# A change to a kernel

A Trainium2 kernel in raw Bass. Each change is traced through the code before it is run; then its result is given, and at the end why.

## The inputs

From the reference program:

~~~python
kernel_name = 'mk_gnn_preln_d4_gnn_r16_1fc772'
~~~

The reference program's inputs, by name, type and shape:

~~~text
x: float32 [6250, 128]
src: int32 [206250]
dst: int32 [206250]
edge_attr_64: float32 [206250, 64]
edge_type_8: int32 [206250]
edge_type_9: int32 [206250]
edge_weight: float32 [206250]
edge_weight1: float32 [206250, 1]
L0_gnn_weight: float32 [8, 128, 128]
L0_gnn_gate_weight: float32 [8, 128, 1]
L1_gnn_We1: float32 [64, 128]
L1_gnn_be1: float32 [128]
L1_gnn_We2: float32 [128, 128]
L1_gnn_be2: float32 [128]
L1_gnn_Wt: float32 [1, 128]
L1_gnn_bt: float32 [128]
L1_gnn_Wn1: float32 [256, 128]
L1_gnn_bn1: float32 [128]
L1_gnn_Wn2: float32 [128, 128]
L1_gnn_bn2: float32 [128]
L2_gnn_W_msg: float32 [128, 128]
L2_gnn_b_msg: float32 [128]
L2_gnn_edge_embed: float32 [9, 128]
L2_gnn_W_ih: float32 [384, 128]
L2_gnn_W_hh: float32 [384, 128]
L2_gnn_b_ih: float32 [384]
L2_gnn_b_hh: float32 [384]
L3_gnn_W1: float32 [128, 128]
L3_gnn_b1: float32 [128]
L3_gnn_W2: float32 [128, 128]
L3_gnn_b2: float32 [128]
L3_gnn_W3: float32 [128, 128]
L3_gnn_b3: float32 [128]
~~~

## The kernel

This version passes the check below. Parts that the changes do not touch are left out, as marked.

~~~python
import concourse.bass as bass
from concourse import mybir
from contextlib import ExitStack
F32 = mybir.dt.float32
I32 = mybir.dt.int32
ALU = mybir.AluOpType
ACT = mybir.ActivationFunctionType
AXX = mybir.AxisListType.X
P = 128
N = 6250
E = 206250
D = 128
NT = -(-N // P)
NP = NT * P
J = 4
CH = J * P
NB = 4
ROUNDS = -(-E // (CH * NB))
NC = ROUNDS * NB
EP = NC * CH
COLS = EP // P
W = 64
ACCW = NP + W
R = 8
NTYPE = 9
TP = 16
# ... lines 27 to 33 left out
HALF = 256
# ... lines 35 to 37 left out
PAIRS = 4
BANKS = 4
PIECES = 7
PT = NT // PIECES
# ... lines 42 to 44 left out
BANK = 512
LIMIT = 256
def bass_gnn(nc, A):
    root = ExitStack()
    with root:
# ... lines 50 to 58 left out
        def sbuf(stack, name, shape, dt=F32):
            return stack.enter_context(nc.sbuf_tensor(name, shape, dt))
        def psum(stack, name, shape=(P, BANK), dt=F32):
            return stack.enter_context(nc.psum_tensor(name, list(shape), dt))
        x = sbuf(root, "x", [P, NT, D])
        type_mem = sbuf(root, "type_mem", [P, ACCW])
        typeT = type_mem[0:TP, :]
# ... lines 66 to 82 left out
        meta = sbuf(edge_scope, "meta", [1, NC, 2], I32)
        iota_w = sbuf(edge_scope, "iota_w", [P, W])
        over = sbuf(edge_scope, "over", [P, 1])
        neg_w = sbuf(edge_scope, "neg_w", [P, NP // W + 2])
# ... lines 87 to 89 left out
        def norm_sems(st, tag):
            return {n: sem(st, f"{tag}_{n}") for n in
                    ("summed", "mean", "centered", "squared", "reduced", "var", "std", "rstd", "relu", "h")}
        def piece(k):
            return slice(k * PT, (k + 1) * PT)
        def norm_vector(dve, s, h, extra_scale=None):
            nc.vector.tensor_reduce(mean[:, :], x[:, :, :], AXX, ALU.add).then_inc(s["summed"], 1)
            dve.wait_ge(s["summed"], 1)
            nc.vector.tensor_scalar(mean[:, :], mean[:, :], 1.0 / D, None, ALU.mult).then_inc(s["mean"], 1)
            dve.wait_ge(s["mean"], 1)
            for k in range(PIECES):
                nc.vector.tensor_tensor(h[:, piece(k), :], x[:, piece(k), :],
                                        mean[:, piece(k)].unsqueeze(2).to_broadcast([P, PT, D]),
                                        ALU.subtract).then_inc(s["centered"], 1)
            for k in range(PIECES):
                dve.wait_ge(s["squared"], k + 1)
                nc.vector.tensor_reduce(ssq[:, piece(k)], square[:, k % 2, :, :], AXX, ALU.add).then_inc(s["reduced"], 1)
            dve.wait_ge(s["reduced"], PIECES)
            nc.vector.tensor_scalar(var[:, :], ssq[:, :], 1.0 / D, EPS, ALU.mult, ALU.add).then_inc(s["var"], 1)
# ... lines 109 to 111 left out
            if extra_scale is not None:
                nc.vector.tensor_tensor(rstd[:, :], rstd[:, :], extra_scale[:, :], ALU.mult).then_inc(s["rstd"], 1)
                dve.wait_ge(s["rstd"], 2)
            for k in range(PIECES):
                dve.wait_ge(s["relu"], k + 1)
                nc.vector.tensor_tensor(h[:, piece(k), :], h[:, piece(k), :],
                                        rstd[:, piece(k)].unsqueeze(2).to_broadcast([P, PT, D]),
                                        ALU.mult).then_inc(s["h"], 1)
        def norm_scalar(act, s, h):
            for k in range(PIECES + 1):
                if k < PIECES:
                    act.wait_ge(s["centered"], k + 1)
                    if k >= 2:
                        act.wait_ge(s["reduced"], k - 1)
                    nc.scalar.activation(square[:, k % 2, :, :], h[:, piece(k), :], ACT.Square).then_inc(s["squared"], 1)
                if k >= 1:
                    act.wait_ge(s["squared"], k)
                    nc.scalar.activation(h[:, piece(k - 1), :], h[:, piece(k - 1), :], ACT.Relu).then_inc(s["relu"], 1)
            act.wait_ge(s["var"], 1)
            nc.scalar.activation(std[:, :], var[:, :], ACT.Sqrt).then_inc(s["std"], 1)
        def window_products(rows, onehot, win, counts, onehot_b):
            for j in range(J):
                last = nc.tensor.matmul(win[:, 0:W], rows[:, j, :], onehot[:, j, :],
                                        start=(j == 0), stop=(j == J - 1))
            for j in range(J if counts is not None else 0):
                last = nc.tensor.matmul(win[0:TP, W:2 * W], counts[:, j, :], onehot_b[:, j, :],
                                        start=(j == 0), stop=(j == J - 1))
            return last
# ... lines 140 to 151 stand in the diff
                onehot[:, :, :], dst_rel[:, bass.ds(c * J, J)].unsqueeze(2).to_broadcast([P, J, W]),
                neg_w[:, bass.ds(w, 1)], iota_w[:, :].unsqueeze(1).to_broadcast([P, J, W]),
                ALU.add, ALU.is_equal)
        def weigh(c, onehot, weight):
            return nc.vector.tensor_tensor(onehot[:, :, :], onehot[:, :, :],
                                           weight[:, bass.ds(c * J, J)].unsqueeze(2)
                                           .to_broadcast([P, J, W]), ALU.mult)
        def open_window(s, c, onehot):
            one_hot(c, 0, onehot).then_inc(s["onehot"], 1)
        def open_weighted_window(s, c, onehot, weight):
            for j in range(J):
                last = nc.vector.tensor_scalar(onehot[:, j, :], iota_w[:, :], dst_rel[:, bass.ds(c * J + j, 1)],
                                               weight[:, bass.ds(c * J + j, 1)], ALU.is_equal, ALU.mult)
            last.then_inc(s["onehot"], 1)
        def high_halves(onehot):
            return onehot.bitcast(BF16).rearrange("p j (w k) -> p j w k", k=2)[:, :, :, 1]
        def add_window(at, win, counts):
            if counts:
                nc.vector.tensor_tensor(typeT[:, bass.ds(at, W)], typeT[:, bass.ds(at, W)],
                                        win[0:TP, W:2 * W], ALU.add)
            return nc.vector.tensor_tensor(acc[:, bass.ds(at, W)], acc[:, bass.ds(at, W)],
                                           win[:, 0:W], ALU.add)
        def close_window(dve, s, q, first, c, least, span, onehot, win, weight=None, counts=False):
            dve.wait_ge(s["added"], c + 1)
            dve.wait_ge(s["window"], c + 1)
            add_window(least, win, counts).then_inc(s["added"], 1)
            with dve.If(span > W - 1):
                dve.reg_mov(first, least)
                with dve.Fori(1, (span >> 6) + 1) as w:
                    n = dve.snap(q, min_val=0, max_val=1 << 24)
                    made = one_hot(c, w, onehot)
                    made.then_inc(s["x_made"], 1)
                    dve.wait_ge(s["x_made"], n + 1)
                    if weight is not None:
                        weigh(c, onehot, weight).then_inc(s["x_weighed"], 1)
                        dve.wait_ge(s["x_weighed"], n + 1)
                    dve.reg_add(first, first, W)
                    dve.sem_inc(s["x_onehot"], 1)
                    dve.wait_ge(s["x_window"], n + 1)
                    at = dve.snap(first, min_val=0, max_val=NP)
                    add_window(at, win, counts).then_inc(s["x_added"], 1)
                    dve.wait_ge(s["x_added"], n + 1)
                    dve.reg_add(q, q, 1)
            dve.sem_inc(s["chunk_done"], 1)
        WINDOW_SEMS = ("onehot", "added", "window", "cleared", "chunk_done", "begun",
                       "x_onehot", "x_window", "x_made", "x_weighed", "x_added")
        rows_in = [root.enter_context(nc.semaphore(f"rows_in{b}")) for b in range(NB)]
# ... lines 199 to 207 left out
        def window_meta(eng, regs, first_chunk):
            eng.load(regs, meta[0:1, bass.ds(first_chunk, len(regs) // 2), :].rearrange("a c k -> a (c k)"))
            v = [eng.snap(r, min_val=0, max_val=NP - 1) for r in regs]
            return v[0::2], v[1::2]
        def load_flag(eng, s, reg):
            eng.sem_inc(s["begun"], 1)
            eng.load([reg], more[0:1, 0:1])
            return eng.snap(reg, min_val=0, max_val=1)
        with ExitStack() as l0:
# ... lines 217 to 225 left out
            with ExitStack() as st:
                dst_rows = sbuf(st, "dst_rows", [ROUNDS, NB * J, P], I32)
                rel = sbuf(st, "rel", [P, COLS], I32)
                later = type_mem[0:ROUNDS, 0:NB * CH].bitcast(I32)
                repeats = type_mem[0:ROUNDS, NB * CH:2 * NB * CH]
# ... lines 231 to 262 left out
                def _(sp):
# ... lines 264 to 269 left out
                    span = NB * CH
                    full = (E - LIMIT) // span
                    sp.wait_ge(s_far, 1)
                    sp.dma_start(later[0:full, :], flat_dst[LIMIT:LIMIT + full * span]
                                 .rearrange("(p e) -> p e", e=span)).then_inc(s_later, 16)
                    sp.dma_start(later[full:full + 1, 0:E - LIMIT - full * span],
                                 flat_dst[LIMIT + full * span:E].unsqueeze(0)).then_inc(s_later, 16)
# ... lines 277 to 280 left out
                    sp.dma_start(meta[:, :, :], A["meta"].unsqueeze(0)).then_inc(s_meta_in, 16)
                    sp.dma_start(record[:, :, 2, :], A["meta"].rearrange("(r b) k -> r (b k)", b=NB)
                                 .unsqueeze(0)).then_inc(s_meta_in, 16)
                    sp.dma_start(both, A["meta"].unsqueeze(0).to_broadcast([P, NC, 2])).then_inc(s_base_in, 16)
# ... lines 285 to 289 left out
                    for k, rows in enumerate((tiles_lo, tiles_hi)):
                        sp.dma_start(rows[:, :], A["tiles"][k:k + 1, :].to_broadcast([GROUNDS, COLS])).then_inc(s_tile_in, 16)
# ... lines 292 to 294 left out
                    sp.dma_start(record[:, 0:GROUNDS, 0:2, :], A["groups"].rearrange("(r a) b -> r a b", a=2)
                                 .unsqueeze(0)).then_inc(s_g_in, 16)
# ... lines 297 to 308 left out
                def _(pool):
# ... lines 310 to 313 left out
                    pool.affine_select(out=ident[:, :], in_=ident[:, :], compare_op=ALU.not_equal, fill=1.0,
                                       base=0, pattern=[[-1, P]], channel_multiplier=1).then_inc(s_id, 1)
# ... lines 316 to 339 left out
                def _(dve):
# ... lines 341 to 352 left out
                    nc.vector.scalar_tensor_tensor(idx8[:, :], src_idx[:, :], float(R), rel[:, :],
                                                   ALU.mult, ALU.add).then_inc(s_ready, 1)
# ... lines 355 to 363 left out
                    nc.vector.scalar_tensor_tensor(keys[:, :, 0], part_b[:, :], float(P), part_a[:, :],
                                                   ALU.mult, ALU.add).then_inc(s_parts, 1)
# ... lines 366 to 369 left out
                    nc.vector.scalar_tensor_tensor(keys[:, :, 1], part_a[:, :], float(GD), part_b[:, :],
                                                   ALU.mult, ALU.add).then_inc(s_parts, 1)
                    dve.wait_ge(s_tile_in, 32)
                    dve.wait_ge(s_id, 13)
                    for k in range(GPR):
# ... lines 375 to 377 left out
                        nc.vector.scalar_tensor_tensor(hit[:, :], tiles_lo[:, :], edge_hi[:, k:k + 1], hit[:, :],
                                                       ALU.is_le, ALU.mult).then_inc(s_hit, 1)
                        dve.wait_ge(s_hit, 4 * k + 2)
                        for to, weight_of in ((glast, up), (gfirst, down)):
                            nc.vector.tensor_tensor(scratch_t[:, :], hit[:, :], weight_of[:, :], ALU.mult).then_inc(s_hit, 1)
# ... lines 383 to 385 left out
                    nc.vector.tensor_scalar(gfirst[:, :], gfirst[:, :], -1.0, float(COLS), ALU.mult, ALU.add).then_inc(s_parts, 1)
# ... lines 387 to 402 left out
            with ExitStack() as st:
# ... lines 404 to 416 left out
                def _(dve):
                    norm_vector(dve, s, h)
                    for t in steps:
# ... lines 420 to 422 left out
                        for k in range(2):
                            last = nc.vector.tensor_tensor(
# ... lines 425 to 481 left out
            def group_vector(dve, s, r, t, g, k, first, more_tiles, key, lo_hot, hi_hot):
# ... lines 483 to 486 left out
                for j in range(PAIRS):
                    last = make_high(key[:, half, j, :], hi_hot[:, half * PAIRS + j, :])
# ... lines 489 to 516 left out
            def load_record(eng, regs, o, groups=True):
                at = 0 if groups else 2
# ... lines 519 to 523 left out
            with ExitStack() as st:
                rows = sbuf(st, "e0_rows", [P, NB, J, D])
                staged = sbuf(st, "e0_staged", [P, 2, NB * J], I32)
                onehot = sbuf(st, "e0_onehot", [P, 2, J, W])
# ... lines 528 to 532 left out
                win = psum(st, "e0_win")
# ... lines 534 to 538 left out
                base = gathers()
# ... lines 540 to 572 left out
                def _(pe):
# ... lines 574 to 579 left out
                    def one_round(o, groups):
                        _, more_tiles, _, span = load_record(pe, regs, o, groups)
# ... lines 582 to 595 left out
                def _(dve):
                    q = dve.alloc_register("e0_dve_q")
                    first = dve.alloc_register("e0_dve_first")
# ... lines 599 to 605 left out
                    dve.sem_inc(s["added"], 1)
                    dve.sem_inc(s["made"], 2)
                    dve.sem_inc(s["chunk_done"], NB)
                    def one_round(o, groups, last=False):
                        gfirst, more_tiles, least, span = load_record(dve, regs, o, groups)
# ... lines 611 to 746 left out
        wn1b = sbuf(w_l1, "wn1b", [P, D])
        wn2 = sbuf(w_l1, "wn2", [P, D])
        we1 = sbuf(w_l1, "we1", [2 * EC, D])
        we2 = sbuf(w_l1, "we2", [P, D])
        cols1 = sbuf(w_l1, "cols1", [P, 4])
        bn1_row = sbuf(w_l1, "bn1_row", [P, D])
        bn2_row = sbuf(w_l1, "bn2_row", [TP, D])
        with ExitStack() as st:
# ... lines 755 to 765 left out
            def _(sp):
                sp.dma_start(wn1a[:, :], A["wn1"][0:D, :]).then_inc(s_w, 16)
                sp.dma_start(wn1b[:, :], A["wn1"][D:2 * D, :]).then_inc(s_w, 16)
# ... lines 769 to 771 left out
                sp.dma_start(we2[:, :], A["we2"]).then_inc(s_w, 16)
                sp.dma_start(bn1_row[:, :], A["bn1"].unsqueeze(0).to_broadcast([P, D])).then_inc(s_w, 16)
                sp.dma_start(bn2_row[:, :], A["bn2"].unsqueeze(0).to_broadcast([TP, D])).then_inc(s_w, 16)
                with nc.allow_non_contiguous_dma(reason="four columns of biases, once"):
                    for k, name in enumerate(("be1", "be2", "wt", "bt")):
                        sp.dma_start(cols1[:, k:k + 1], A[name].unsqueeze(1)).then_inc(s_w2, 16)
# ... lines 778 to 783 left out
            def _(pe):
                for q in range(QUADS):
                    if q >= 2:
                        pe.wait_ge(s_relu, q - 1)
                    for i, t in enumerate(quad(q)):
                        last = nc.tensor.transpose(pT[:, q % 2, i * P:(i + 1) * P],
                                                   acc[:, t * P:(t + 1) * P], ident[:, :])
                    last.then_inc(s_T, 1)
                pe.wait_ge(s["h"], PIECES)
                pe.wait_ge(s_w, 128)
                for q in range(QUADS + 1):
                    if q < QUADS:
                        if q >= 2:
                            pe.wait_ge(s_hT, q - 1)
                        for i, t in enumerate(quad(q)):
                            last = nc.tensor.transpose(pU[:, q % 2, i * P:(i + 1) * P], h[:, t, :], ident[:, :])
                        last.then_inc(s_U, 1)
                    if q >= 1:
# ... lines 802 to 805 left out
                        for i, t in enumerate(quad(u)):
                            last = nc.tensor.matmul(pO[:, u % 2, i * D:(i + 1) * D],
                                                    hT[:, u % 2, i * P:(i + 1) * P], wn1a[:, :],
                                                    start=True, stop=True)
                        last.then_inc(s_prod, 1)
            @block.scalar
            def _(act):
                for q in range(QUADS):
# ... lines 814 to 817 left out
                    nc.scalar.activation(relu_sum[:, q % 2, 0:n, :],
                                         pT[:, q % 2, 0:n * D].rearrange("p (t d) -> p t d", d=D),
                                         ACT.Relu).then_inc(s_relu, 1)
# ... lines 821 to 828 left out
            def _(dve):
                for q in range(QUADS):
                    tiles = slice(quad(q)[0], quad(q)[-1] + 1)
                    dve.wait_ge(s_relu, q + 1)
                    nc.vector.tensor_tensor(x[:, tiles, :], x[:, tiles, :], relu_sum[:, q % 2, 0:len(quad(q)), :],
                                            ALU.add).then_inc(s_x, 1)
                dve.wait_ge(s_x, QUADS)
                norm_vector(dve, s, h)
                dve.wait_ge(s["h"], PIECES)
                nc.vector.tensor_tensor(x[:, :, :], x[:, :, :], h[:, :, :], ALU.add).then_inc(s_xh, 1)
                dve.wait_ge(s_xh, 1)
                for q in range(QUADS):
                    n = len(quad(q))
                    tiles = slice(quad(q)[0], quad(q)[-1] + 1)
                    dve.wait_ge(s_prod, q + 1)
                    nc.vector.tensor_tensor(h[:, tiles, :], pO[:, q % 2, 0:n * D].rearrange("p (t d) -> p t d", d=D),
                                            bn1_row[:, :].unsqueeze(1).to_broadcast([P, n, D]),
                                            ALU.add).then_inc(s_out, 1)
        with ExitStack() as st:
            type_f = sbuf(st, "type_f", [P, COLS])
# ... lines 849 to 865 stand in the diff
            s = {n: sem(st, f"e1_{n}") for n in WINDOW_SEMS +
                 ("types", "p1", "hid", "p2", "tw", "ef", "p3", "z", "msg", "type_in")}
            index_in, edges_in, times_in = (
                [sem(st, f"e1_{n}{k}") for k in range(2)] for n in ("index_in", "edges_in", "times_in"))
# ... lines 870 to 890 stand in the diff
                return b // NB % 2, (c - b % SPR) * (16 // SPR) + 16
            @block.sync
            def _(sp):
                def load(half, r):
                    sp.dma_start(staged[:, half, :], src_idx[:, bass.ds(r * (NB * J), NB * J)]).then_inc(index_in[half], 16)
                    sp.dma_start(edge_in[:, half, :, :], A["edge_T"][bass.ds(r * NB, NB), :, :]
                                 .rearrange("(q a) k e -> (a k) q e", a=2)).then_inc(edges_in[half], 16)
                    sp.dma_start(time_in[:, half, :, :].rearrange("p b e -> p (b e)"),
                                 A["time_rows"].rearrange("(r b) e -> r (b e)", b=NB)[bass.ds(r, 1), :]
                                 .to_broadcast([P, NB * CH])).then_inc(times_in[half], 16)
                def reload(half, r):
                    for b in range(NB):
                        sp.wait_ge(rows_in[b], base + 16 * J * (r - 1))
                    sp.sem_inc(s["begun"], 1)
                    sp.wait_ge(s["p1"], (r - 1) * NB)
                    sp.wait_ge(s["tw"], (r - 1) * NB)
                    sp.sem_inc(s["begun"], 1)
                    load(half, r)
                load(0, 0)
# ... lines 910 to 912 left out
                with sp.Fori(1, (ROUNDS - 1) // 2) as o:
# ... lines 914 to 916 left out
            def _(pool):
                def one_round(half, r, before, first):
                    pool.wait_ge(index_in[half], 16 * before + 16)
                    for b in range(NB):
                        if not first:
                            pool.wait_ge(s["z"], r * NB + b - (NB - 1))
                        pool.sem_inc(s["begun"], 1)
                        for j in range(J):
                            pool.indirect_dma_start(
                                rows[:, b, j, :], None, A["table1"],
                                bass.IndirectOffsetOnAxis(ap=staged[:, half, b * J + j:b * J + j + 1], axis=0),
                            ).then_inc(rows_in[b], 16)
                one_round(0, 0, 0, True)
                with pool.Fori(0, (ROUNDS - 1) // 2) as o:
                    one_round(1, 2 * o + 1, o, False)
                    one_round(0, 2 * o + 2, o + 1, False)
            @block.tensor
            def _(pe):
                q = pe.alloc_register("e1_pe_q")
                regs = [pe.alloc_register(f"e1_pe_m{k}") for k in range(2 * SPR)]
                pe.reg_mov(q, 0)
                spans = []
                def load_meta(first):
                    spans[:] = window_meta(pe, regs, first)[1]
# ... lines 941 to 1004 stand in the diff
                first = dve.alloc_register("e1_dve_first")
                regs = [dve.alloc_register(f"e1_dve_m{k}") for k in range(2 * SPR)]
                nc.vector.memset(acc[:, :], 0.0).then_inc(s["cleared"], 1)
                nc.vector.memset(typeT[:, :], 0.0).then_inc(s["cleared"], 1)
                dve.wait_ge(s["type_in"], 16)
                nc.vector.tensor_scalar(type_f[:, :], type_i[:, :], 0.0, float(NTYPE - 1),
                                        ALU.max, ALU.min).then_inc(s["cleared"], 1)
                dve.wait_ge(s["cleared"], 3)
                dve.reg_mov(q, 0)
                dve.sem_inc(s["added"], 1)
                m = []
# ... lines 1016 to 1051 stand in the diff
            s = norm_sems(st, "n2")
            s_O, s_x, s_D, s_deg, s_root = (sem(st, f"n2_{n}") for n in ("O", "x", "D", "deg", "root"))
            st.callback(clear_semaphores)
            block = st.enter_context(nc.Block())
            @block.tensor
            def _(pe):
                for t in range(NT):
                    nc.tensor.matmul(pD[:, t:t + 1], typeT[:, t * P:(t + 1) * P], ones[0:TP, 0:1],
                                     start=True, stop=True).then_inc(s_D, 1)
                for q in range(QUADS):
                    if q >= 2:
                        pe.wait_ge(s_x, q - 1)
                    for i, t in enumerate(quad(q)):
                        to = pO[:, q % 2, i * D:(i + 1) * D]
                        nc.tensor.matmul(to, acc[:, t * P:(t + 1) * P], wn2[:, :], start=True, stop=False)
                        last = nc.tensor.matmul(to, typeT[:, t * P:(t + 1) * P], bn2_row[:, :], start=False, stop=True)
                    last.then_inc(s_O, 1)
            @block.vector
            def _(dve):
                dve.wait_ge(s_D, NT)
                nc.vector.tensor_scalar(dinv[:, :], pD[:, 0:NT], 1.0, 1.0, ALU.add, ALU.max).then_inc(s_deg, 1)
                for q in range(QUADS):
# ... lines 1074 to 1076 left out
                    nc.vector.tensor_tensor(x[:, tiles, :], x[:, tiles, :],
                                            pO[:, q % 2, 0:n * D].rearrange("p (t d) -> p t d", d=D),
                                            ALU.add).then_inc(s_x, 1)
# ... lines 1080 to 1091 left out
        def split_scalar(act, s, parts, source, at, size, count, gap):
            dst = [parts[k][:, bass.ds(at, size), :] for k in range(3)]
            nc.scalar.activation(dst[0], source, ACT.Copy).then_inc(s["part"], 1)
            act.wait_ge(s["rest"], 2 * count + 1)
            nc.scalar.activation(dst[1], gap, ACT.Copy).then_inc(s["part"], 1)
            act.wait_ge(s["rest"], 2 * count + 2)
            nc.scalar.activation(dst[2], gap, ACT.Copy).then_inc(s["part"], 1)
        def split_vector(dve, s, parts, source, at, size, count, gap):
            dve.wait_ge(s["part"], 3 * count + 1)
            nc.vector.tensor_tensor(gap, source, parts[0][:, bass.ds(at, size), :], ALU.subtract).then_inc(s["rest"], 1)
            dve.wait_ge(s["part"], 3 * count + 2)
            nc.vector.tensor_tensor(gap, gap, parts[1][:, bass.ds(at, size), :], ALU.subtract).then_inc(s["rest"], 1)
# ... lines 1104 to 1176 left out
        def product(pe, s, above, loaded, ring, digit_ring, parts, sums, c, k, tiles, self_loops):
            width = tiles * P
            def tile_products(block, i, t, start=False, stop=False):
                if tiles == NCH // P:
                    counts, to = block[:, :, i, :], sums[:, k, :].rearrange("p (h d) -> p h d", d=HALF)
                else:
                    counts, to = block[:, 0, i, 0:width], sums[:, k, 0:width]
                for part in range(3):
                    last = nc.tensor.matmul(to, parts[part][:, bass.ds(t, 1), :], counts,
# ... lines 1186 to 1188 left out
            for j in range(PIECES):
                pe.wait_ge(loaded[j], c * 16 + 16)
                if j == PIECES - 1:
                    with pe.If(above > 0):
                        with pe.Fori(1, PLANES) as plane:
                            with pe.Fori(0, PIECES) as m:
                                n = (c * (PLANES - 1) + plane - 1) * PIECES + m
                                pe.wait_ge(s["d_loaded"], n * 16 + 16)
                                for i in range(PT):
                                    last = tile_products(digit_ring, i, m * PT + i)
                                last.then_inc(s["d_used"], 1)
                for i in range(PT):
                    t = j * PT + i
                    last = tile_products(ring[:, j, :, :, :], i, t, t == 0, t == NT - 1)
                last.then_inc(s["used"], 1)
# ... lines 1204 to 1208 left out
        with ExitStack() as l2:
            parts = [sbuf(l2, f"parts2{k}", [P, NT, D], BF16)[:, :, :] for k in range(3)]
            split_all("split2", parts)
            with ExitStack() as st:
# ... lines 1213 to 1246 left out
                def _(pool):
                    pool.dma_start(wmsg[:, :], A["wmsgT"]).then_inc(weights_in[0], 16)
                    pool.dma_start(emb[:, :], A["emb"]).then_inc(weights_in[0], 16)
                    pool.dma_start(bmsg[:, :], A["bmsg"].unsqueeze(0).to_broadcast([TP, D])).then_inc(weights_in[0], 16)
                    pool.dma_start(wih[:, :], A["wihT"]).then_inc(weights_in[0], 16)
                    pool.dma_start(whh[:, :], A["whhT"]).then_inc(weights_in[0], 16)
                    pool.dma_start(bih[:, :], A["bih"].unsqueeze(0).to_broadcast([P, 3 * D])).then_inc(weights_in[0], 16)
                    pool.dma_start(bhh[:, :], A["bhh"].unsqueeze(0).to_broadcast([P, 3 * D])).then_inc(weights_in[0], 16)
                @block.tensor
                def _(pe):
                    above = product_setup(pe, s)
                    pe.wait_ge(weights_in[0], 112)
                    def step(c, k, tiles, before):
                        if tiles:
                            product(pe, s, above, loaded, ring, digit_ring, parts, sums, c, k, tiles, False)
                        if not before:
                            return
                        u = c - 1
                        width = before * P
                        cols = bass.ds(u * NCH, width)
                        pe.wait_ge(s["out"], u + 3)
                        pe.wait_ge(s["held"], u + 1)
                        nc.tensor.matmul(pM[:, 0:width], wmsg[:, :], agg[:, (k + 1) % 2, 0:width], start=True, stop=False)
                        nc.tensor.matmul(pM[:, 0:width], emb[:, :], typeT[:, cols], start=False, stop=True)
                        for i in range(before):
                            last = nc.tensor.transpose(pT[:, i * P:(i + 1) * P],
                                                       held[:, (k + 1) % 2, i, :], ident[:, :])
                        last.then_inc(s["MT"], 1)
                        pe.wait_ge(s["mh"], u + 1)
                        for i in range(before):
                            tile = slice(i * P, (i + 1) * P)
                            to = pR[:, i // 2, (i % 2) * 2 * D:(i % 2 + 1) * 2 * D]
                            nc.tensor.matmul(to, mT[:, tile], wih[:, G2], start=True, stop=False)
                            nc.tensor.matmul(to, hT[:, tile], whh[:, G2], start=False, stop=True)
                            to = pN[:, i // 2, (i % 2) * 2 * D:(i % 2) * 2 * D + D]
                            nc.tensor.matmul(to, mT[:, tile], wih[:, G1], start=True, stop=True)
                            to = pN[:, i // 2, (i % 2) * 2 * D + D:(i % 2 + 1) * 2 * D]
                            last = nc.tensor.matmul(to, hT[:, tile], whh[:, G1], start=True, stop=True)
                        last.then_inc(s["gates"], 1)
# ... lines 1286 to 1288 left out
                def _(act):
                    act.sem_inc(s["out"], 2)
                    def step(c, k, tiles, before):
                        if before:
                            u = c - 1
                            width = before * P
                            act.wait_ge(s["MT"], u + 1)
                            nc.scalar.activation(mT[:, 0:width], pM[:, 0:width], ACT.Copy)
                            nc.scalar.activation(hT[:, 0:width], pT[:, 0:width], ACT.Copy).then_inc(s["mh"], 1)
                            act.wait_ge(s["rz_in"], u + 1)
                            nc.scalar.activation(rz[:, 0:before, :], rz[:, 0:before, :], ACT.Sigmoid).then_inc(s["rz"], 1)
                            act.wait_ge(s["pre"], u + 1)
                            nc.scalar.activation(new[:, 0:before, :], pre[:, 0:before, :], ACT.Tanh).then_inc(s["new"], 1)
                            act.wait_ge(s["x"], u + 1)
                        if tiles:
                            act.wait_ge(s["used"], c * PIECES + 2 * PIECES)
                            nc.scalar.activation(agg[:, k, 0:tiles * P], sums[:, k, 0:tiles * P],
                                                 ACT.Copy).then_inc(s["out"], 1)
                    run_chunks(step)(act)
                @block.vector
                def _(dve):
# ... lines 1310 to 1313 left out
                    def step(c, k, tiles, before):
                        if before:
                            gru(c - 1, before)
                        if tiles:
                            nc.vector.tensor_copy(held[:, k, 0:tiles, :],
                                                  h[:, bass.ds(c * 4, tiles), :]).then_inc(s["held"], 1)
                    def gru(u, before):
                        dve.wait_ge(s["gates"], u + 1)
                        b = slice(0, before)
                        def add_bias(to, bank, part, row):
                            for i in range(0, before, 2):
                                n = min(2, before - i)
                                pair = bank[:, i // 2, 0:n * 2 * D].rearrange("p (i g) -> p i g", i=n)[:, :, part]
                                last = nc.vector.tensor_tensor(
# ... lines 1328 to 1339 left out
                        at = bass.ds(u * 4, before)
# ... lines 1341 to 1363 left out
        for conv in range(3):
            last_conv = conv == 2
            with ExitStack() as st:
# ... lines 1367 to 1399 left out
                def _(pe):
                    above = product_setup(pe, s)
                    pe.wait_ge(weights_in[0], w_base + 32)
                    def step(c, k, tiles, before):
                        if tiles:
                            product(pe, s, above, loaded, ring, digit_ring, now, sums, c, k, tiles, True)
                        if before:
                            pe.wait_ge(s["out"], c + 2)
                            for i in range(before):
                                last = nc.tensor.matmul(pO[:, i * P:(i + 1) * P],
                                                        agg[:, (k + 1) % 2, i * P:(i + 1) * P], w[:, :],
                                                        start=True, stop=True)
                            last.then_inc(s["O"], 1)
                    run_chunks(step)(pe)
                @block.scalar
                def _(act):
                    act.sem_inc(s["out"], 2)
                    def step(c, k, tiles, before):
                        if before:
                            u = c - 1
                            act.wait_ge(s["y"], u + 1)
                            if not last_conv:
                                for i in range(before):
                                    last = nc.scalar.activation(y[:, i, :], y[:, i, :], ACT.Relu,
                                                                scale=dinv[:, bass.ds(u * 4 + i, 1)])
                                last.then_inc(s["h"], 1)
                                act.wait_ge(s["h"], u + 1)
                                split_scalar(act, s, then, y[:, 0:before, :], u * 4, before, u, gap[:, 0:before, :])
                                act.wait_ge(s["part"], 3 * u + 3)
                        if tiles:
                            act.wait_ge(s["used"], c * PIECES + 2 * PIECES)
                            nc.scalar.activation(agg[:, k, 0:tiles * P], sums[:, k, 0:tiles * P],
                                                 ACT.Copy).then_inc(s["out"], 1)
                    run_chunks(step)(act)
                @block.vector
                def _(dve):
                    dve.wait_ge(weights_in[0], w_base + 32)
                    def step(c, k, tiles, before):
                        if not before:
                            return
                        u = c - 1
                        dve.wait_ge(s["O"], u + 1)
                        for i in range(before):
                            last = nc.vector.scalar_tensor_tensor(y[:, i, :], pO[:, i * P:(i + 1) * P],
                                                                  dinv[:, bass.ds(u * 4 + i, 1)], bias[:, :],
                                                                  ALU.mult, ALU.add)
                        last.then_inc(s["y"], 1)
                        if last_conv:
                            dve.wait_ge(s["y"], u + 1)
                            at = bass.ds(u * 4, before)
                            nc.vector.tensor_tensor(x[:, at, :], x[:, at, :], y[:, 0:before, :], ALU.add).then_inc(s["x"], 1)
                            dve.wait_ge(s["x"], u + 1)
                        else:
                            dve.wait_ge(s["h"], u + 1)
                            split_vector(dve, s, then, y[:, 0:before, :], u * 4, before, u, gap[:, 0:before, :])
                            dve.wait_ge(s["part"], 3 * u + 3)
# ... lines 1456 to 1504 left out
~~~

## The check

Each version is built for the chip and then run in the instruction-level simulator with its race detector on. The run must end, and the outputs must be finite and agree with the reference within bounds. A version can fail by a data race, a semaphore race, a deadlock, NaN or inf, wrong values, a read of memory that it has not written, or a refusal by the build. The simulator fills memory that was never written with NaN and refuses most reads of bytes that still belong to an earlier tile.

## Change 1, to the kernel above

~~~diff
--- before.py
+++ after.py
@@ -140,12 +140,14 @@
         def window_tensor(pe, s, c, rows, onehot, win, counts=None, onehot_b=None):
             pe.wait_ge(s["onehot"], c + 1)
             window_products(rows, onehot, win, counts, onehot_b).then_inc(s["window"], 1)
-        def more_windows_tensor(pe, s, q, span, rows, onehot, win, counts=None, onehot_b=None):
+        def more_windows_tensor(pe, s, q, span, rows, onehot, win, counts=None, onehot_b=None, drained=False):
             with pe.If(span > W - 1):
                 with pe.Fori(0, span >> 6):
                     n = pe.snap(q, min_val=0, max_val=1 << 24)
                     pe.wait_ge(s["x_onehot"], n + 1)
                     window_products(rows, onehot, win, counts, onehot_b).then_inc(s["x_window"], 1)
+                    if drained:
+                        pe.wait_ge(s["x_added"], n + 1)
                     pe.reg_add(q, q, 1)
         def one_hot(c, w, onehot):
             return nc.vector.scalar_tensor_tensor(
@@ -849,17 +851,17 @@
             type_i = sbuf(st, "type_i", [P, COLS], I32)
             rows = sbuf(st, "e1_rows", [P, NB, J, D])
             staged = sbuf(st, "e1_staged", [P, 2, NB * J], I32)
-            onehot = sbuf(st, "e1_onehot", [P, 2, J, W])
-            oh_type = sbuf(st, "e1_oh_type", [P, 2, J, TP], BF16)
+            onehot = sbuf(st, "e1_onehot", [P, NB, J, W])
+            oh_type = sbuf(st, "e1_oh_type", [P, NB, J, TP], BF16)
             inputs = h[:, :, :].rearrange("p t d -> p (t d)")
             edge_in = inputs[:, 0:2 * NB * CH // 2].rearrange("p (k a e) -> p k a e", k=2, e=CH)
             time_in = inputs[:, NB * CH:3 * NB * CH].rearrange("p (k b e) -> p k b e", k=2, e=CH)
-            hid = sbuf(st, "e1_hid", [P, 2, CH])
-            tw = sbuf(st, "e1_tw", [P, 2, CH])
-            ef = sbuf(st, "e1_ef", [P, 2, CH])
+            hid = sbuf(st, "e1_hid", [P, NB, CH])
+            tw = sbuf(st, "e1_tw", [P, NB, CH])
+            ef = sbuf(st, "e1_ef", [P, NB, CH])
             z = sbuf(st, "e1_z", [P, 2, CH])
-            msg = sbuf(st, "e1_msg", [P, 2, J, D])
-            win = psum(st, "e1_win")
+            msg = sbuf(st, "e1_msg", [P, NB, J, D])
+            win = psum(st, "e1_win", [P, 2, BANK])
             p1 = psum(st, "e1_p1", [P, 2, BANK])
             p2 = psum(st, "e1_p2", [P, 2, BANK])
             p3 = psum(st, "e1_p3", [P, 2, BANK])
@@ -870,21 +872,24 @@
             base = gathers()
             st.callback(clear_semaphores)
             block = st.enter_context(nc.Block())
-            LAG = 3
             SPR = 2 * NB
-            def run_steps(eng, step, load_meta=lambda first: None):
+            HEAD = SPR + NB
+            TAIL = 7
+            P2, EF, P3, Z, MSG, WIN, ADD = 2, 3, 4, 5, 5, 6, 7
+            def run_steps(eng, step, load_meta=lambda first: None, lag=0):
                 load_meta(0)
-                for c in range(NB):
+                for c in range(HEAD):
                     step(c, c, True)
-                with eng.Fori(0, (NC - NB) // SPR) as o:
-                    load_meta(o * SPR + NB - LAG)
+                with eng.Fori(0, (NC - HEAD) // SPR) as o:
+                    load_meta(o * SPR + HEAD - lag)
                     for b in range(SPR):
-                        step(o * SPR + NB + b, NB + b, False)
-                load_meta(NC - SPR)
-                for c in range(NC, NC + LAG):
+                        step(o * SPR + HEAD + b, HEAD + b, False)
+                if lag:
+                    load_meta(NC - SPR)
+                for c in range(NC, NC + TAIL):
                     step(c, c, True)
-            def summed(c, b, edge):
-                return b - NB if not edge else 0 if c < NB else c - LAG - (NC - SPR)
+            def held_at(c, b, edge, lag):
+                return b - HEAD if not edge else c - lag if c < HEAD else c - lag - (NC - SPR)
             def live(c, edge):
                 return not edge or 0 <= c < NC
             def loaded_of(c, b):
@@ -941,64 +946,60 @@
                 def step(c, b, edge):
                     if b % 2 == 0 and live(c, edge):
                         at, count = loaded_of(c, b)
-                        pe.wait_ge(edges_in[at], count)
+                        if b % NB == 0:
+                            pe.wait_ge(edges_in[at], count)
                         if not edge or c >= 2:
                             pe.wait_ge(s["hid"], c)
                         for k in range(2):
                             half = slice(k * EC, (k + 1) * EC)
                             nc.tensor.matmul(p1[:, k, :], we1[half, :], edge_in[half, at, b % NB // 2, :],
                                              start=True, stop=True).then_inc(s["p1"], 1)
-                    if live(c - 1, edge):
-                        pe.wait_ge(s["hid"], c)
-                        if not edge or c - 1 >= 2:
-                            pe.wait_ge(s["ef"], c - 2)
-                        nc.tensor.matmul(p2[:, (b - 1) % 2, :], we2[:, :], hid[:, (b - 1) % 2, :],
+                    if live(c - P3, edge):
+                        pe.wait_ge(s["ef"], c - P3 + 1)
+                    if live(c - P2, edge):
+                        if not live(c, edge):
+                            pe.wait_ge(s["hid"], c - P2 + 1)
+                        nc.tensor.matmul(p2[:, b % 2, :], we2[:, :], hid[:, (b - P2) % NB, :],
                                          start=True, stop=True).then_inc(s["p2"], 1)
-                    if live(c - 3, edge):
-                        pe.wait_ge(s["msg"], c - 2)
-                        sources = msg[:, (b - 3) % 2, :, :], onehot[:, (b - 3) % 2, :, :], win, \
-                            oh_type[:, (b - 3) % 2, :, :], high_halves(onehot[:, (b - 3) % 2, :, :])
-                        window_tensor(pe, s, c - 3, *sources)
-                    if live(c - 2, edge):
-                        pe.wait_ge(s["ef"], c - 1)
-                        if not edge or c - 2 >= 2:
-                            pe.wait_ge(s["z"], c - 3)
+                    if live(c - WIN, edge):
+                        pe.wait_ge(s["msg"], c - WIN + 1)
+                        if not edge or c - WIN >= 2:
+                            pe.wait_ge(s["added"], c - WIN)
+                        k = (b - WIN) % NB
+                        sources = msg[:, k, :, :], onehot[:, k, :, :], win[:, b % 2, :], \
+                            oh_type[:, k, :, :], high_halves(onehot[:, k, :, :])
+                        window_tensor(pe, s, c - WIN, *sources)
+                    if live(c - P3, edge):
+                        k = (b - P3) % NB
                         for j in range(J):
-                            last = nc.tensor.matmul(p3[:, (b - 2) % 2, j * P:(j + 1) * P],
-                                                    ef[:, (b - 2) % 2, j * P:(j + 1) * P], wn1b[:, :],
+                            last = nc.tensor.matmul(p3[:, b % 2, j * P:(j + 1) * P],
+                                                    ef[:, k, j * P:(j + 1) * P], wn1b[:, :],
                                                     start=True, stop=True)
                         last.then_inc(s["p3"], 1)
-                    if live(c - 3, edge):
-                        more_windows_tensor(pe, s, q, spans[summed(c, b, edge)], *sources)
-                run_steps(pe, step, load_meta)
+                    if live(c - WIN, edge):
+                        more_windows_tensor(pe, s, q, spans[held_at(c, b, edge, WIN)], *sources, drained=True)
+                run_steps(pe, step, load_meta, WIN)
             @block.scalar
             def _(act):
                 def step(c, b, edge):
+                    if live(c - MSG, edge):
+                        act.wait_ge(s["z"], c - MSG + 1)
+                        nc.scalar.activation(msg[:, (b - MSG) % NB, :, :].rearrange("p j d -> p (j d)"),
+                                             z[:, (b - MSG) % 2, :], ACT.Relu).then_inc(s["msg"], 1)
                     if live(c, edge):
                         at, count = loaded_of(c, b)
-                        act.wait_ge(times_in[at], count)
-                        if not edge or c >= 2:
-                            act.wait_ge(s["ef"], c - 1)
-                        nc.scalar.activation(tw[:, b % 2, :], time_in[:, at, b % NB, :], ACT.Sigmoid,
+                        if b % NB == 0:
+                            act.wait_ge(times_in[at], count)
+                        if not edge or c >= NB:
+                            act.wait_ge(s["ef"], c - NB + 1)
+                        nc.scalar.activation(tw[:, b % NB, :], time_in[:, at, b % NB, :], ACT.Sigmoid,
                                              bias=cols1[:, 3:4], scale=cols1[:, 2:3]).then_inc(s["tw"], 1)
                         act.wait_ge(s["p1"], c + 1)
-                        if not edge or c >= 2:
-                            act.wait_ge(s["p2"], c - 1)
-                        nc.scalar.activation(hid[:, b % 2, :], p1[:, b % 2, :], ACT.Relu,
+                        if not edge or c >= NB:
+                            act.wait_ge(s["p2"], c - NB + 1)
+                        nc.scalar.activation(hid[:, b % NB, :], p1[:, b % 2, :], ACT.Relu,
                                              bias=cols1[:, 0:1]).then_inc(s["hid"], 1)
-                    if live(c - 2, edge):
-                        act.wait_ge(s["z"], c - 1)
-                        if not edge or c - 2 >= 2:
-                            act.wait_ge(s["chunk_done"], c - 3)
-                        nc.scalar.activation(msg[:, (b - 2) % 2, :, :].rearrange("p j d -> p (j d)"),
-                                             z[:, (b - 2) % 2, :], ACT.Relu).then_inc(s["msg"], 1)
-                for c in range(NB):
-                    step(c, c, True)
-                with act.Fori(0, (NC - NB) // SPR - 1) as o:
-                    for b in range(SPR):
-                        step(o * SPR + NB + b, NB + b, False)
-                for c in range(NC - SPR, NC + LAG):
-                    step(c, c, True)
+                run_steps(act, step)
             @block.vector
             def _(dve):
                 q = dve.alloc_register("e1_dve_q")
@@ -1016,36 +1017,35 @@
                 def load_meta(first_chunk):
                     m[:] = window_meta(dve, regs, first_chunk)
                 def step(c, b, edge):
-                    if live(c - 2, edge):
-                        k = (b - 2) % 2
+                    if live(c - Z, edge):
+                        dve.wait_ge(s["p3"], c - Z + 1)
+                        k = (b - Z) % 2
+                        slot = (b - Z) % NB
+                        dve.wait_ge(rows_in[slot], base + (c - Z - slot) * (16 * J // NB) + 16 * J)
+                        if not edge or c - Z >= 2:
+                            dve.wait_ge(s["msg"], c - Z - 1)
+                        nc.vector.tensor_tensor(z[:, k, :], p3[:, (b - 1) % 2, :],
+                                                rows[:, slot, :, :].rearrange("p j d -> p (j d)"),
+                                                ALU.add).then_inc(s["z"], 1)
+                    if live(c - EF, edge):
+                        dve.wait_ge(s["p2"], c - EF + 1)
+                        dve.wait_ge(s["tw"], c - EF + 1)
+                        k = (b - EF) % NB
+                        nc.vector.scalar_tensor_tensor(ef[:, k, :], p2[:, (b - 1) % 2, :], cols1[:, 1:2], tw[:, k, :],
+                                                       ALU.add, ALU.mult).then_inc(s["ef"], 1)
+                    if live(c - Z, edge):
+                        k = (b - Z) % NB
                         nc.vector.tensor_tensor(
                             oh_type[:, k, :, :], iota_w[:, 0:TP].unsqueeze(1).to_broadcast([P, J, TP]),
-                            type_f[:, bass.ds((c - 2) * J, J)].unsqueeze(2).to_broadcast([P, J, TP]),
+                            type_f[:, bass.ds((c - Z) * J, J)].unsqueeze(2).to_broadcast([P, J, TP]),
                             ALU.is_equal).then_inc(s["types"], 1)
-                        open_window(s, c - 2, onehot[:, k, :, :])
-                    if live(c - 1, edge):
-                        dve.wait_ge(s["p2"], c)
-                        dve.wait_ge(s["tw"], c)
-                        if not edge or c - 1 >= 2:
-                            dve.wait_ge(s["p3"], c - 2)
-                        k = (b - 1) % 2
-                        nc.vector.scalar_tensor_tensor(ef[:, k, :], p2[:, k, :], cols1[:, 1:2], tw[:, k, :],
-                                                       ALU.add, ALU.mult).then_inc(s["ef"], 1)
-                    if live(c - 3, edge):
-                        least, span = (v[summed(c, b, edge)] for v in m)
-                        k = (b - 3) % 2
-                        close_window(dve, s, q, first, c - 3, least, span, onehot[:, k, :, :], win, counts=True)
-                    if live(c - 2, edge):
-                        dve.wait_ge(s["p3"], c - 1)
-                        k = (b - 2) % 2
-                        slot = (b - 2) % NB
-                        dve.wait_ge(rows_in[slot], base + (c - 2 - slot) * (16 * J // NB) + 16 * J)
-                        if not edge or c - 2 >= 2:
-                            dve.wait_ge(s["msg"], c - 3)
-                        nc.vector.tensor_tensor(z[:, k, :], p3[:, k, :],
-                                                rows[:, (b - 2) % NB, :, :].rearrange("p j d -> p (j d)"),
-                                                ALU.add).then_inc(s["z"], 1)
-                run_steps(dve, step, load_meta)
+                        open_window(s, c - Z, onehot[:, k, :, :])
+                    if live(c - ADD, edge):
+                        least, span = (v[held_at(c, b, edge, ADD)] for v in m)
+                        k = (b - ADD) % NB
+                        close_window(dve, s, q, first, c - ADD, least, span, onehot[:, k, :, :], win[:, (b - 1) % 2, :],
+                                     counts=True)
+                run_steps(dve, step, load_meta, ADD)
         with ExitStack() as st:
             pO = psum(st, "p2O", [P, 2, BANK])
             pD = psum(st, "p2D")
~~~

### Trace

1. Hunks, in order.
- `more_windows_tensor` gains `drained`, a PE wait on `x_added` inside the extra-window loop.
- `onehot`, `oh_type`, `hid`, `tw`, `ef` and `msg` go from 2 slots to NB=4. `z` stays at 2. `win` goes from one bank to two.
- `LAG` becomes `HEAD=12`, `TAIL=7` and P2=2, EF=3, P3=4, Z=5, MSG=5, WIN=6, ADD=7. `run_steps` takes `lag`; `held_at` replaces `summed`.
- PE step: `hid`, `ef` and `z` waits changed, `added` wait new, edge wait only at `b % NB == 0`.
- ACT step: msg moves first, its `chunk_done` wait goes, and ring waits are NB deep.
- DVE step: order becomes z, ef, types/onehot, close; the `p3` wait before ef goes.

2. Loop ranges. ROUNDS = ceil(206250/2048) = 101, NC = 404. (404-12)/8 = 49 exactly, so the steps are 0..11, 12..403 and 404..410. SPR is a multiple of 4, so `b` agrees with `c` modulo 2 and 4. `loaded_of`: c=b=8 gives half 0, count 32; c=12, b=12 gives half 1, (12-4)*2+16 = 32; c=16, b=16 gives half 0, count 48; c=20, b=12 gives half 1, count 48. Each matches that round's load number in its half.

3. Metadata. PE lag 6: the head uses indices 0..5 of chunks 0..7. The loop loads from 8o+6 and uses b-12, so c=12 gets chunk 6. The tail loads 396 and uses 404-6-396=2 up to 7. DVE lag 7: the head uses 0..4, the loop starts at 8o+5, the tail uses 1..7, and chunk 403 is closed at c=410. All indices stay within eight pairs.

4. Do writer and reader banks agree? p2: PE writes chunk n at c=n+2 in bank n%2; DVE reads at n+3 with `(b - 1) % 2`, which is n%2. p3: written at n+4 in n%2, read at n+5 with `(b - 1) % 2`, again n%2. win: written at n+6, read at n+7 with `(b - 1) % 2`, n%2. p1 keeps its parity rule. The banks agree.

5. PSUM reuse.
- p1: at even c, `pe.wait_ge(s["hid"], c)` covers chunks c-2 and c-1.
- p2: chunk c-2 overwrites c-4, and `wait_ge(s["ef"], c - P3 + 1)` covers exactly c-4. At c=2 and 3 the banks are new. At c=405, c-4=401 is live and the wait is there.
- p3: chunk c-4 overwrites c-6, whose z reader no longer has a direct PE wait. PE has already waited `msg >= c-5`; ACT issued that msg only after `z >= c-5`. The path DVE, ACT, PE closes it, and c-6 is live in every step that needs it (c=6..407).
- win: chunk c-6 overwrites c-8. `added` starts at 1 and is n+2 after chunk n, so chunk c-8 needs c-6, the value waited for.

6. Are extra windows safe in a bank that `added` releases after the base add alone? `drained` makes PE wait `x_added >= n+1` for every extra window before it leaves, so later use of the bank follows those reads too. Both engines count q from 0 and take the same span; DVE alone increments `x_added`.

7. SBUF slots.
- hid: ACT chunk n waits `p2 >= n-3`, so p2 of n-4 has read its slot.
- tw: ACT waits `ef >= n-3`, likewise.
- ef: DVE writes chunk n at step n+3 over n-4; the same step's z first waits `p3 >= n-1`. Chunk 4 at step 7 has z of chunk 2 live; chunk 403 at 406 has z of 401 live.
- z: chunk n waits `msg >= n-1`, so n-2 has been read.
- onehot and oh_type: chunk n is written at DVE step n+5; n-4 was closed, extra windows included, at step n+3.
- msg: ACT writes chunk n after `z >= n+1`. That z comes on DVE after chunk n-4's close, which waited for `window` and all `x_window`. This replaces the `chunk_done` wait.

8. PE reads hid for chunk c-2 without its own wait while c is live. Even c waited `hid >= c`; odd c inherits `hid >= c-1` from the step before, just what chunk c-2 needs. At c=404 and 405 the explicit wait asks 403 and 404. It holds.

9. The thinned input waits: edges are waited for at c=0,4,8..., and the count covers the whole round. The next load of a half waits `p1 >= (r-1)*NB` and `tw >= (r-1)*NB`, so no increment of a later load can come before the wait it might meet. Rows keep their z-based release: chunk n's slot is reused only after `z >= n+1`. The lines `910 to 912` and `914 to 916` are left out, but are untouched.

10. Deadlock? PE step c needs hid c-1 (ACT step c-1), ef c-4 (DVE step c-1), msg c-6 (ACT c-1), added for c-8 (DVE c-1). ACT step c-1 needs z c-6 (DVE c-1), p1 and p2 from PE steps up to c-1. DVE step c-1 needs p3 c-6 and p2 c-4 (PE step c-2), msg c-8 (ACT c-3), window c-8 (PE c-2). Every edge goes backward.
The tight place is PE parked in the extra windows of chunk c-6 at step c. DVE closes it at step c+1, after z of c-4 (p3 issued earlier in PE step c), ef of c-2 (p2 likewise) and msg c-6 (ACT c-1). The p3 products precede `more_windows_tensor`, so DVE arrives.
Loads: round r needs gathers through r-2, whose last release is z of chunk 4r-9 at DVE step 4r-4, before step 4r.

11. Operand legality. DVE's z and ef each take one PSUM tensor; the Trainium skill allows at most one. `win[:, b % 2, :]` is a [P,512] view, and each product stays in one bank. The counts group starts after the sums group has ended, so its clearing of written bits harms no open sum. DVE reading bank n%2 while PE writes the other is no collision. New slots are all written before their first read (steps 4, 5, 7).

12. Space. PSUM here is 2+2+2+2 = 8 banks, the full eight. The printed layer-2 scope appears to fill eight also (sums, pM, pT, pR, pN), so no root bank shows, though declarations there are left out. SBUF grows by 2048+256+3*4096+4096 = 18688 bytes per partition. Visible large items (x, type_mem, acc, h, four COLS arrays, meta, weights, rows and rings) come to about 184 KB of roughly 213 KB; other declarations are left out, so the total cannot be formed.

13. Forecast. No ordering fault turned up. The riskiest access is PE overwriting p3 without a `z` wait, closed by `pe.wait_ge(s["msg"], c - WIN + 1)`; next is msg reuse without `chunk_done`, closed by ACT's z wait. The remaining doubt is unseen allocation. The version is expected to pass.

Verdict before the run: it passes the check (chance of passing: 84 in 100).

### Result

The version passed the check. It also gave the right result on a Trainium2 chip.

## Why change 1 passed

A near version failed with a data race:

~~~text
RaceCondition: Single-core race (core 0)
READ(e1_hid) without proper synchronization with prior op WRITE(e1_hid) which is Activation instruction #2171, but this READ is only synchronized with Activation instructions through #2169.
Prior Instruction I-7335 : ACT Activation wait:S[e1_p2]>=R[Activation_tmp_7288] out=[dt.float32@e1_hid_set+1024:[[2048, 128], [1, 512]]] in=[dt.float32@e1_p1_set:[[1024, 128], [1, 512]], dt.float32@cols1_set:[[4, 128], [1, 1]], 1, 0] func=ActivationFunctionType.Relu  update:S[e1_hid]++1
[cut]
~~~

From that version to this one:

~~~diff
--- before.py
+++ after.py
@@ -958,4 +958,6 @@
                         pe.wait_ge(s["ef"], c - P3 + 1)
                     if live(c - P2, edge):
+                        if not live(c, edge):
+                            pe.wait_ge(s["hid"], c - P2 + 1)
                         nc.tensor.matmul(p2[:, b % 2, :], we2[:, :], hid[:, (b - P2) % NB, :],
                                          start=True, stop=True).then_inc(s["p2"], 1)
~~~

The weak place is the PE read of `hid` two steps after ACT writes it. The kernel before the change waited `pe.wait_ge(s["hid"], c)` under `live(c - 1, edge)` at every product. After the change that wait stands inside `live(c, edge)` on even steps. While chunks arrive, it covers chunks c-2 and c-1, so the following odd step inherits what it needs.

In the tail it is gone. The last such wait, at c=402, asks for 402 and covers chunks up to 401. Chunks 402 and 403 are read at c=404 and 405. There `if not live(c, edge):` brings `pe.wait_ge(s["hid"], c - P2 + 1)`, asking 403 and 404.

The near version lacks those two lines. Its message names a `Relu` write at `e1_hid_set+1024` with partition step 2048: slot 2 of four 512-element slots, which is chunk 402's. The reading PE instruction is cut, but is likely the `p2` product at c=404. ACT issues msg of 397, tw of 402, then hid of 402 in step 402. PE at c=403 waited for msg of 397, which fits "through #2169" against #2171.

The rule comes from the code and message: a cross-engine read needs a wait that covers its writer.

The trace in hindsight. Step 8 decided it: it found the inherited wait and the two explicit tail waits, 403 and 404, exactly what the near version lacked. Recounted: 49 loop trips, tail 404 to 410, DVE metadata 1 to 7, growth 18688 bytes. Step 12 rested on left-out declarations; the build and run settle that SBUF and PSUM fit. The trace ranked `p3` and `msg` reuse as riskiest, while the near run shows the `hid` tail to be the weak place.

To carry over. When a pipeline stage is moved further behind its producer and its wait is left under the producer's liveness condition, trace the drain steps after the last producer step and check that each remaining read has a wait covering its own chunk.
